# Attention units reordered across token stacks: new plan, more PV products sharing the score banks, weight splits moved to later units

A Trainium2 kernel in raw Bass, reviewed for correctness before it was run.

## The reference

~~~python
import numpy as np
import jax
import jax.numpy as jnp
def _softmax(x, axis=-1):
    return jax.nn.softmax(x, axis=axis)
def _gelu(x):
    return jax.nn.gelu(x, approximate=True)
def _silu(x):
    return jax.nn.silu(x)
def _sigmoid(x):
    return jax.nn.sigmoid(x)
def _layernorm(x, axis=-1, eps=1e-05):
    m = jnp.mean(x, axis=axis, keepdims=True)
    v = jnp.var(x, axis=axis, keepdims=True)
    return (x - m) / jnp.sqrt(v + eps)
def _scatter_add(tgt, idx, src, axis=0):
    return tgt.at[idx].add(src)
def _segment_sum(src, seg, n):
    return jax.ops.segment_sum(src, seg, n)
kernel_name = 'mk_audio_tower_d1_tok_audfeat1024_r4_b59509'
def setup_inputs(seed: int=0):
    np.random.seed(seed)
    _w = jnp.asarray
    def _rec_inputs():
        import jax
        import jax.numpy as jnp
        _rk = jax.random.key(seed)
        x = -0.000494162 + 1.00033 * jax.random.normal(jax.random.fold_in(_rk, 1), (64, 1, 750), jnp.float32)
        return x
    x = _rec_inputs()
    def _L0_tok_setup():
        import jax, jax.numpy as jnp
        import numpy as np
        from jax import lax
        B, C_IN, L = (8, 1, 120000)
        DIMS, HEAD = (256, 16)
        HEAD_DIM = DIMS // HEAD
        GROUPS = DIMS // 8
        def _conv1d(x, w, b, stride, pad, groups=1):
            y = lax.conv_general_dilated(x, w, window_strides=(stride,), padding=[(pad, pad)], dimension_numbers=('NCH', 'OIH', 'NCH'), feature_group_count=groups)
            return y + b[None, :, None]
        def _gelu(v):
            return jax.nn.gelu(v, approximate=False)
        key = jax.random.key(seed)
        ks = jax.random.split(key, 12)
        s = 0.02
        inp = {'x': jax.random.normal(ks[0], (B, C_IN, L), dtype=jnp.float32), 'w1': jax.random.normal(ks[1], (DIMS // 8, C_IN, 15), dtype=jnp.float32) * s, 'b1': jnp.zeros((DIMS // 8,), dtype=jnp.float32), 'w2': jax.random.normal(ks[2], (DIMS // 4, DIMS // 8, 7), dtype=jnp.float32) * s, 'b2': jnp.zeros((DIMS // 4,), dtype=jnp.float32), 'w3': jax.random.normal(ks[3], (DIMS, DIMS // 4, 9), dtype=jnp.float32) * s, 'b3': jnp.zeros((DIMS,), dtype=jnp.float32), 'w4': jax.random.normal(ks[4], (DIMS, DIMS // GROUPS, 3), dtype=jnp.float32) * s, 'b4': jnp.zeros((DIMS,), dtype=jnp.float32), 'w5': jax.random.normal(ks[5], (DIMS, DIMS, 1), dtype=jnp.float32) * s, 'b5': jnp.zeros((DIMS,), dtype=jnp.float32), 'rope_freqs': 1.0 / 50.0 ** (jnp.arange(0, HEAD_DIM, 2, dtype=jnp.float32) / HEAD_DIM), 'norm_w': jnp.ones((DIMS,), dtype=jnp.float32)}
        return inp
    _L0_tok_all = _L0_tok_setup()
    _L0_tok_in = {k: v for k, v in _L0_tok_all.items() if k in ('w1', 'b1', 'w2', 'b2', 'w3', 'b3', 'w4', 'b4', 'w5', 'b5', 'rope_freqs', 'norm_w')}
    del _L0_tok_all
    def _L0_attn_setup():
        import jax, jax.numpy as jnp
        import numpy as np
        HEADS = 32
        DIM_HEAD = 32
        EPS = 1e-06
        key = jax.random.key(seed)
        k1, k2, k3 = jax.random.split(key, 3)
        b, n, dim = (2, 512, 256)
        x = jax.random.normal(k1, (b, n, dim), dtype=jnp.float32)
        w_qkv = jax.random.normal(k2, (dim, 3 * HEADS * DIM_HEAD), dtype=jnp.float32) * dim ** (-0.5)
        w_out = jax.random.normal(k3, (HEADS * DIM_HEAD, dim), dtype=jnp.float32) * dim ** (-0.5)
        b_out = jnp.zeros((dim,), dtype=jnp.float32)
        ln_gamma = jnp.ones((dim,), dtype=jnp.float32)
        ln_beta = jnp.zeros((dim,), dtype=jnp.float32)
        return {'x': x, 'w_qkv': w_qkv, 'w_out': w_out, 'b_out': b_out, 'ln_gamma': ln_gamma, 'ln_beta': ln_beta}
    _L0_attn_all = _L0_attn_setup()
    _L0_attn_in = {k: v for k, v in _L0_attn_all.items() if k in ('w_qkv', 'w_out', 'b_out', 'ln_gamma', 'ln_beta')}
    del _L0_attn_all
    def _L0_ffn_setup():
        import jax, jax.numpy as jnp
        import numpy as np
        TOP_K = 2
        key = jax.random.key(seed)
        kx, kg, k1, k2 = jax.random.split(key, 4)
        B, T, D, E, H = (4, 256, 256, 8, 512)
        x = jax.random.normal(kx, (B, T, D), dtype=jnp.float32)
        Wg = jax.random.normal(kg, (D, E), dtype=jnp.float32) * 0.02
        W1 = jax.random.normal(k1, (E, D, H), dtype=jnp.float32) * 0.02
        W2 = jax.random.normal(k2, (E, H, D), dtype=jnp.float32) * 0.02
        return {'x': x, 'Wg': Wg, 'W1': W1, 'W2': W2}
    _L0_ffn_all = _L0_ffn_setup()
    _L0_ffn_in = {k: v for k, v in _L0_ffn_all.items() if k in ('Wg', 'W1', 'W2')}
    del _L0_ffn_all
    return {'x': x, 'L0_tok_w1': _L0_tok_in['w1'], 'L0_tok_b1': _L0_tok_in['b1'], 'L0_tok_w2': _L0_tok_in['w2'], 'L0_tok_b2': _L0_tok_in['b2'], 'L0_tok_w3': _L0_tok_in['w3'], 'L0_tok_b3': _L0_tok_in['b3'], 'L0_tok_w4': _L0_tok_in['w4'], 'L0_tok_b4': _L0_tok_in['b4'], 'L0_tok_w5': _L0_tok_in['w5'], 'L0_tok_b5': _L0_tok_in['b5'], 'L0_tok_rope_freqs': _L0_tok_in['rope_freqs'], 'L0_tok_norm_w': _L0_tok_in['norm_w'], 'L0_attn_w_qkv': _L0_attn_in['w_qkv'], 'L0_attn_w_out': _L0_attn_in['w_out'], 'L0_attn_b_out': _L0_attn_in['b_out'], 'L0_attn_ln_gamma': _L0_attn_in['ln_gamma'], 'L0_attn_ln_beta': _L0_attn_in['ln_beta'], 'L0_ffn_Wg': _L0_ffn_in['Wg'], 'L0_ffn_W1': _L0_ffn_in['W1'], 'L0_ffn_W2': _L0_ffn_in['W2']}
def reference(x, L0_tok_w1, L0_tok_b1, L0_tok_w2, L0_tok_b2, L0_tok_w3, L0_tok_b3, L0_tok_w4, L0_tok_b4, L0_tok_w5, L0_tok_b5, L0_tok_rope_freqs, L0_tok_norm_w, L0_attn_w_qkv, L0_attn_w_out, L0_attn_b_out, L0_attn_ln_gamma, L0_attn_ln_beta, L0_ffn_Wg, L0_ffn_W1, L0_ffn_W2):
    import jax
    import jax.numpy as jnp
    def _L0_tok_ref(x, w1, b1, w2, b2, w3, b3, w4, b4, w5, b5, rope_freqs, norm_w):
        import jax, jax.numpy as jnp
        import numpy as np
        from jax import lax
        B, C_IN, L = (8, 1, 120000)
        DIMS, HEAD = (256, 16)
        HEAD_DIM = DIMS // HEAD
        GROUPS = DIMS // 8
        def _conv1d(x, w, b, stride, pad, groups=1):
            y = lax.conv_general_dilated(x, w, window_strides=(stride,), padding=[(pad, pad)], dimension_numbers=('NCH', 'OIH', 'NCH'), feature_group_count=groups)
            return y + b[None, :, None]
        def _gelu(v):
            return jax.nn.gelu(v, approximate=False)
        h = _gelu(_conv1d(x, w1, b1, stride=8, pad=7))
        h = _gelu(_conv1d(h, w2, b2, stride=4, pad=3))
        h = _gelu(_conv1d(h, w3, b3, stride=5, pad=4))
        h = _gelu(_conv1d(h, w4, b4, stride=1, pad=1, groups=GROUPS))
        h = _gelu(_conv1d(h, w5, b5, stride=1, pad=0))
        h = jnp.transpose(h, (0, 2, 1))
        Bb, T, D = h.shape
        xh = h.reshape(Bb, T, HEAD, HEAD_DIM).transpose(0, 2, 1, 3)
        t = jnp.arange(T, dtype=jnp.float32)
        ang = t[:, None] * rope_freqs[None, :]
        cos, sin = (jnp.cos(ang), jnp.sin(ang))
        xp = xh.reshape(Bb, HEAD, T, HEAD_DIM // 2, 2)
        xr, xi = (xp[..., 0], xp[..., 1])
        out_r = xr * cos - xi * sin
        out_i = xr * sin + xi * cos
        xh = jnp.stack([out_r, out_i], axis=-1).reshape(Bb, HEAD, T, HEAD_DIM)
        h = xh.transpose(0, 2, 1, 3).reshape(Bb, T, D)
        ms = jnp.mean(h * h, axis=-1, keepdims=True)
        return h * jax.lax.rsqrt(ms + 1e-08) * norm_w
    def _L0_attn_ref(x, w_qkv, w_out, b_out, ln_gamma, ln_beta):
        import jax, jax.numpy as jnp
        import numpy as np
        HEADS = 32
        DIM_HEAD = 32
        EPS = 1e-06
        b, n, dim = x.shape
        scale = DIM_HEAD ** (-0.5)
        qkv = x @ w_qkv
        qkv = qkv.reshape(b, n, 3, HEADS, DIM_HEAD)
        qkv = jnp.transpose(qkv, (2, 0, 3, 1, 4))
        q, k, v = (qkv[0], qkv[1], qkv[2])
        dots = jnp.einsum('bhnd,bhmd->bhnm', q, k) * scale
        attn = jax.nn.softmax(dots, axis=-1)
        out = jnp.einsum('bhnm,bhmd->bhnd', attn, v)
        out = jnp.transpose(out, (0, 2, 1, 3)).reshape(b, n, HEADS * DIM_HEAD)
        out = out @ w_out + b_out
        mu = jnp.mean(out, axis=-1, keepdims=True)
        var = jnp.mean((out - mu) ** 2, axis=-1, keepdims=True)
        out = (out - mu) / jnp.sqrt(var + EPS) * ln_gamma + ln_beta
        return out
    def _L0_ffn_ref(x, Wg, W1, W2):
        import jax, jax.numpy as jnp
        import numpy as np
        TOP_K = 2
        B, T, D = x.shape
        E = W1.shape[0]
        logits = jnp.einsum('btd,de->bte', x, Wg)
        probs = jax.nn.softmax(logits, axis=-1)
        top_w, top_i = jax.lax.top_k(probs, TOP_K)
        top_w = top_w / (jnp.sum(top_w, axis=-1, keepdims=True) + 1e-08)
        N = B * T
        oh = jax.nn.one_hot(top_i.reshape(N, TOP_K), E, dtype=x.dtype)
        combine = jnp.sum(oh * top_w.reshape(N, TOP_K)[..., None], axis=1)
        xt = x.reshape(N, D)
        h = jnp.einsum('td,edh->teh', xt, W1)
        h = jnp.square(jax.nn.relu(h))
        y = jnp.einsum('teh,ehd->ted', h, W2)
        out = jnp.einsum('te,ted->td', combine, y)
        return out.reshape(B, T, D)
    h = _L0_tok_ref(x, L0_tok_w1, L0_tok_b1, L0_tok_w2, L0_tok_b2, L0_tok_w3, L0_tok_b3, L0_tok_w4, L0_tok_b4, L0_tok_w5, L0_tok_b5, L0_tok_rope_freqs, L0_tok_norm_w)
    h = h + _L0_attn_ref(_layernorm(h, axis=-1), L0_attn_w_qkv, L0_attn_w_out, L0_attn_b_out, L0_attn_ln_gamma, L0_attn_ln_beta)
    h = h + _L0_ffn_ref(_layernorm(h, axis=-1), L0_ffn_Wg, L0_ffn_W1, L0_ffn_W2)
    return h
_drawn_inputs = setup_inputs
def setup_inputs(seed=0):
    import zlib
    import numpy as np
    out = dict(_drawn_inputs(seed))
    spreads = {'L0_tok_b1': (0.0, 0.8),
     'L0_tok_b2': (0.0, 0.8),
     'L0_tok_b3': (0.0, 0.8),
     'L0_tok_b4': (0.0, 0.535),
     'L0_tok_b5': (0.0, 0.1),
     'L0_tok_norm_w': (1.0, 0.2),
     'L0_attn_b_out': (0.0, 0.1),
     'L0_attn_ln_gamma': (1.0, 0.2),
     'L0_attn_ln_beta': (0.0, 0.1)}
    factors = {'x': 8.0,
     'L0_tok_w1': 8.0,
     'L0_tok_w2': 8.0,
     'L0_tok_w3': 8.0,
     'L0_tok_w4': 6.597,
     'L0_ffn_Wg': 2.984}
    for name, (base, spread) in spreads.items():
        noise = np.random.default_rng([zlib.crc32(name.encode()), seed]).standard_normal(out[name].shape)
        drawn = base * np.exp(spread * noise) if base else spread * noise
        out[name] = jnp.asarray(drawn.astype(out[name].dtype))
    for name, factor in factors.items():
        out[name] = (out[name] * factor).astype(out[name].dtype)
    return out
~~~

## The kernel before

This version passed the check below.

Parts that the change does not touch are left out, as marked.

~~~python
from contextlib import ExitStack
import concourse.bass as bass
from concourse import mybir
F32 = mybir.dt.float32
F32R = mybir.dt.float32r
BF16 = mybir.dt.bfloat16
ALU = mybir.AluOpType
ACT = mybir.ActivationFunctionType
AX = mybir.AxisListType
P = 128
CLIPS = 64
FRAMES = 5
DIM = 256
KC = DIM // P
HEADS, HEAD_DIM = 32, 32
INNER = HEADS * HEAD_DIM
HC = INNER // P
EXPERTS, HIDDEN = 8, 512
HK = HIDDEN // P
Q4 = 4
GROUP_CLIPS = 6
GT = GROUP_CLIPS * FRAMES
GROUPS = -(-CLIPS // GROUP_CLIPS)
STACKS = -(-GROUPS // Q4)
SLOTS = STACKS * P
TOK = GROUPS * GT
FULL_GROUPS = CLIPS // GROUP_CLIPS
REST_CLIPS = CLIPS - FULL_GROUPS * GROUP_CLIPS
C1, K1, S1, PAD1 = 32, 15, 8, 7
PER = 4
WINDOW = S1 * (PER - 1) + K1
L1 = 94
BLOCKS = 24
C2, K2, PAD2 = 64, 7, 3
L2 = 24
C3, K3, S3, PAD3 = 256, 9, 5, 4
PAIRS = (K3 + 1) // 2
H2_COLS = PAD3 + L2 + 1
BANK = 512
C1_STEP = BANK // CLIPS
C_PARTS = BLOCKS // C1_STEP
PAIR_COUNT = HC // 2
UNITS = STACKS * PAIR_COUNT
DEPTH = 3
SCOLS = 2 * GT
PROJ_BANK = 4
SHARED_PV = 3
OUT_BANK = (7, 7, 0)
TURN_BANK = (3, 2, 7)
UP_BANK = (1, 2, 3, 0)
WARM = (5, 3, 24, 12, 4, 4)
POOL_STORES = (1,)
RAW_SLOTS, SPLIT_SLOTS = 4, 3
ECOLS = KC * HIDDEN + HK * DIM
PIECES = 4
PIECE = ECOLS // PIECES
SCALE = float(HEAD_DIM) ** -0.5
PI = 3.14159265358979
TWO_PI_HI, TWO_PI_MID, TWO_PI_LO = 6.28125, 1.9353071693331003e-03, 1.025271e-11
ROUNDER = 12582912.0
LN_EPS, RMS_EPS, ATT_EPS, TOP_EPS = 1e-5, 1e-8, 1e-6, 1e-8
COL_B1, COL_B2, COL_B3, COL_B4, COL_FRAME, COL_FREQ, COL_PHASE, COL_SIGN, SMALL = 0, 1, 2, 4, 6, 7, 39, 71, 103
ROW_NORM, ROW_BOUT, ROW_GAMMA, ROW_BETA, ROW_B5, ROWS = range(6)
def unit_of(u):
    s, p = divmod(u, PAIR_COUNT)
    return s, p, min(Q4, GROUPS - Q4 * s)
def build(nc, xw, small, w2, w3, w45, rows, consts, w_qkv, w_out, W1, W2, out):
    with ExitStack() as ctx:
        def sb(name, shape, dt=F32, life=ctx):
            return life.enter_context(nc.sbuf_tensor(name, shape, dt))
        def sem(name):
            return ctx.enter_context(nc.semaphore(name))
        with ExitStack() as conv:
            xw_s = sb("xw_s", [WINDOW, P + BLOCKS * CLIPS], life=conv)
            w2_s = sb("w2_s", [P, 2, C2], life=conv)
            w3_s = sb("w3_s", [P, PAIRS, C3], life=conv)
            w45_s = sb("w45_s", [P, KC * 3 * P + KC * DIM], life=conv)
            h1 = sb("h1", [P, (BLOCKS + 1) * CLIPS], life=conv)
            h2 = sb("h2", [P, H2_COLS, CLIPS], life=conv)
            h3 = sb("h3", [P, KC, FRAMES + 2, CLIPS], life=conv)
            h4 = sb("h4", [P, KC, SLOTS], life=conv)
        raw = sb("raw", [P, RAW_SLOTS, ECOLS])
        w4_s = w45_s[:, 0:KC * 3 * P].rearrange("p (m j o) -> p m j o", m=KC, j=3)
        w5_s = w45_s[:, KC * 3 * P:].rearrange("p (k o) -> p k o", k=KC)
        sb("conv_rest", [P, 1280])
        with ExitStack() as early:
            qkv_raw = sb("qkv_raw", [P, KC, 3 * INNER], life=early)
        att_hi = sb("att_hi", [P, HC, SLOTS], F32R)
# ... lines 89 to 130 left out
        hb = sb("hb", [P, STACKS, DIM])
        prob = sb("prob", [P, DEPTH, Q4 * 2, 32])
        probT = sb("probT", [P, DEPTH, Q4 * 2, 32])
        smax = sb("smax", [P, DEPTH, Q4 * 2])
        ssum = sb("ssum", [P, DEPTH, Q4 * 2])
        gate_hi = sb("gate_hi", [P, KC, EXPERTS], F32R)
        gate_lo = sb("gate_lo", [P, KC, EXPERTS], F32R)
# ... lines 138 to 146 left out
        ps = ctx.enter_context(nc.psum_tensor("ps", [P, 8, BANK], F32))
# ... lines 148 to 167 left out
        xn_ready, xT_mm, xT_high, xT_low = sem("xn_ready"), sem("xT_mm"), sem("xT_high"), sem("xT_low")
        raw_low_pool = sem("raw_low_pool")
        qkv_high, qkv_low, qkv_low_pool = sem("qkv_high"), sem("qkv_low"), sem("qkv_low_pool")
        proj_mm, proj_out = sem("proj_mm"), sem("proj_out")
        score_mm, s_max, s_shift, s_exp = sem("score_mm"), sem("s_max"), sem("s_shift"), sem("s_exp")
        s_sum, s_inv, s_norm, s_turn = sem("s_sum"), sem("s_inv"), sem("s_norm"), sem("s_turn")
        pv_mm, att_high, att_low, att_zero = sem("pv_mm"), sem("att_high"), sem("att_low"), sem("att_zero")
        out_mm, out_bias = sem("out_mm"), sem("out_bias")
        ln_scaled, hb_ready = sem("ln_scaled"), sem("hb_ready")
        raw_high, raw_low = sem("raw_high"), sem("raw_low")
        gate_mm, g_step, g_exp, comb_ready = sem("gate_mm"), sem("g_step"), sem("g_exp"), sem("comb_ready")
        up_mm, relu_done, sq_done = sem("up_mm"), sem("relu_done"), sem("sq_done")
        hid_high, hid_low = sem("hid_high"), sem("hid_low")
        down_mm, mixed = sem("down_mm"), sem("mixed")
        stored, stored_pool = sem("stored"), sem("stored_pool")
        def v(s, *halves):
            return ("project", [("v", s, half) for half in halves])
        def qk(p, first=0, end=4):
            return ("project", [(kind, hc) for hc in (2 * p, 2 * p + 1) for kind in "qk"][first:end])
        plan = [v(0, 0), ("turn 1", 1), v(0, 1), ("turn 1", 2), qk(0),
                ("scores", 0), qk(1),
                ("scores", 1), qk(2),
                ("scores", 2), qk(3, 0, 2), ("pv", 0), qk(3, 2, 4),
                ("scores", 3), v(1, 0), ("pv", 1), v(1, 1),
                ("scores", 4), v(2, 0), ("pv", 2), v(2, 1),
                ("scores", 5), ("pv", 3),
                ("scores", 6), ("pv", 4),
                ("scores", 7), ("out", 0),
                ("scores", 8), ("residual", 0), ("pv", 5),
                ("scores", 9), ("normalize", 0), ("pv", 6),
                ("scores", 10), ("pv", 7),
                ("scores", 11), ("pv", 8), ("finish", 11), ("out", 1), ("pv", 9), ("residual", 1), ("turn 2", 0),
                ("pv", 10), ("normalize", 1), ("pv", 11), ("turn 2", 1), ("out", 2)]
        items = [it for what, some in plan if what == "project" for it in some]
        item_at = {it: i for i, it in enumerate(items)}
        def done_before(kind, step):
            return sum(what == kind for what, _ in plan[:plan.index(step)])
        piece_order = [4, 5, 0, 2, 1, 3]
        DVE_LOW = 4
        def piece_of(it):
            if it[0] == "v":
                return 4 + it[2]
            return (0 if it[0] == "q" else 2) + it[1] // 4
        split_after = {u: [] for u in range(UNITS)}
        for n in range(PIECES * (1 + SPLIT_SLOTS)):
            split_after[n if n < PIECES else PIECES + 1 + (n - PIECES) // 2].append(divmod(n, PIECES))
        def for_pool(j, piece):
            return 1 <= j <= SPLIT_SLOTS and piece % 2 == 1
        def low_count(j, pieces, of_pool):
            order = [divmod(n, PIECES) for n in range(PIECES * j + pieces)]
            return sum(for_pool(*it) == of_pool for it in order)
        def steps_of(u):
            at = plan.index(("scores", u))
            end = plan.index(("scores", u + 1)) if u + 1 < UNITS else len(plan)
            return plan[at + 1:end]
        def moving(x, kc, first=0, end=GROUPS):
            return x[:, kc, :].rearrange("p (g t) -> p g t", t=32)[:, first:end, 0:GT]
        def down_at(e, s):
            if e == EXPERTS - 1:
                return ps[:, (6, 7, 0)[s], 0:DIM]
            return ps[:, 4 + 2 * (e % 2) + s // 2, DIM * (s % 2):DIM * (s % 2) + DIM]
        def pads(x):
            g = x.rearrange("p n (g t) -> p n g t", t=32)
            return g[:, :, 0:GROUPS, GT:], g[:, :, GROUPS, :]
        def product(pe, dst, pairs):
            for i, ((w_hi, w_lo), (x_hi, x_lo)) in enumerate(pairs):
                pe.matmul(dst, w_hi, x_hi, start=(i == 0), stop=False)
                pe.matmul(dst, w_hi, x_lo, start=False, stop=False)
                last = pe.matmul(dst, w_lo, x_hi, start=False, stop=(i == len(pairs) - 1))
            return last
        def att_copy(dst, u):
            s, p, quads = unit_of(u)
            base = 0 if u < SHARED_PV else PROJ_BANK
            d = dst[:, 2 * p:2 * p + 2, P * s:P * (s + 1)].rearrange("p c (q i) -> p q c i", q=Q4)
            a = ps[:, base:base + Q4, 0:SCOLS].rearrange("p q (c t) -> p q c t", t=GT)
            return d[:, 0:quads, :, 0:GT], a[:, 0:quads]
        out_rows = out.rearrange("b t d -> (b t) d")
        block = ctx.enter_context(nc.Block())
        @block.sync
        def _(sp):
            for c in range(C_PARTS):
                a = slice(P + BANK * c if c else 0, P + BANK * (c + 1))
                sp.dma_start(xw_s[:, a], xw[:, a]).then_inc(ld_x[c], 16)
                if c == 0:
# ... lines 252 to 265 left out
            for j in range(EXPERTS + 1):
                slot = j % RAW_SLOTS
                if j >= RAW_SLOTS:
                    sp.wait_ge(raw_high, PIECES * (j - RAW_SLOTS + 1))
                    sp.wait_ge(raw_low, low_count(j - RAW_SLOTS, PIECES, False))
                    if j > RAW_SLOTS:
                        sp.wait_ge(raw_low_pool, low_count(j - RAW_SLOTS, PIECES, True))
                if j == 0:
                    sp.dma_start(raw[:, slot, :].rearrange("p (k d) -> p k d", k=HC),
# ... lines 275 to 279 left out
                sp.dma_start(raw[:, slot, KC * HIDDEN:].rearrange("p (k n) -> p k n", k=HK),
                             W2[e].rearrange("(k p) n -> p k n", p=P)).then_inc(ld_raw[slot], 16)
            for g in range(GROUPS):
                s, q = divmod(g, Q4)
                if q in POOL_STORES:
                    continue
                sp.wait_ge(mixed, STACKS * (EXPERTS - 1) + s + 1)
                n = min(GT, CLIPS * FRAMES - GT * g)
                sp.dma_start(out_rows[GT * g:GT * g + n, :], h[32 * q:32 * q + n, s, :]).then_inc(stored, 16)
            by_pool = sum(g % Q4 in POOL_STORES for g in range(GROUPS))
            sp.wait_ge(stored, 16 * (GROUPS - by_pool))
            sp.wait_ge(stored_pool, 16 * by_pool)
        @block.tensor
        def _(pe):
# ... lines 294 to 316 left out
            for m in range(KC):
                for j in range(PAIRS):
                    k = P if 2 * j + 1 < K3 else C2
                    x = h2[0:k, 2 * j:2 * j + S3 * (FRAMES - 1) + 1:S3, :]
                    mm = pe.matmul(ps[:, 6 + m, 0:FRAMES * CLIPS], w3_s[0:k, j, P * m:P * (m + 1)], x,
# ... lines 322 to 335 left out
            for s in range(STACKS):
# ... lines 337 to 339 left out
                mm.then_inc(conv5_mm, 1)
            def turn(n, s, bank):
                pe.wait_ge(xn_ready, STACKS * n + s + 1)
                for k in range(KC):
# ... lines 344 to 348 left out
            def project(some):
                for it in some:
                    i = item_at[it]
                    piece = piece_order.index(piece_of(it)) + 1
                    pe.wait_ge(qkv_high, piece)
                    if piece <= DVE_LOW:
                        pe.wait_ge(qkv_low, piece)
                    else:
                        pe.wait_ge(qkv_low_pool, piece - DVE_LOW)
                    if i >= 4:
                        pe.wait_ge(proj_out, i - 3)
                    bank = PROJ_BANK + i % 4
                    if it[0] == "v":
                        _, s, half = it
                        at = 2 * INNER + half * BANK
                        mm = product(pe, ps[:, bank, :],
                                     [((xT_hi[:, k, P * s:P * (s + 1)], xT_lo[:, k, P * s:P * (s + 1)]),
                                       (qkv_hi[:, k, at:at + BANK], qkv_lo[:, k, at:at + BANK])) for k in range(KC)])
                    else:
                        at = (0 if it[0] == "q" else INNER) + it[1] * P
                        mm = product(pe, ps[:, bank, 0:TOK],
                                     [((qkv_hi[:, k, at:at + P], qkv_lo[:, k, at:at + P]),
                                       (moving(xT_hi, k), moving(xT_lo, k))) for k in range(KC)])
                    mm.then_inc(proj_mm, 1)
            def scores(u):
                s, p, quads = unit_of(u)
                if s == 0:
                    pe.wait_ge(proj_out, item_at[("k", 2 * p + 1)] + 1)
                if u >= 1:
                    pe.wait_ge(s_shift, u)
                shared = min(SHARED_PV, done_before("pv", ("scores", u)))
                if shared and u <= SHARED_PV + 2:
                    pe.wait_ge(att_high, shared)
                    pe.wait_ge(att_low, shared)
                for b in range(Q4):
                    pe.matmul(ps[:, b, 0:SCOLS], maskq_s[32 * b:32 * b + GROUP_CLIPS, :],
                              maskk_s[32 * b:32 * b + GROUP_CLIPS, :], start=True, stop=True)
                for hcl in range(2):
                    for q in range(quads):
                        g = Q4 * s + q
                        for b in range(Q4):
                            rows_ = slice(32 * b, 32 * b + 32)
                            mm = pe.matmul(ps[32 * q:32 * q + GT, b, GT * hcl:GT * (hcl + 1)],
                                           qT[rows_, 2 * p + hcl, GT * g:GT * (g + 1)],
                                           kT[rows_, 2 * p + hcl, GT * g:GT * (g + 1)],
                                           start=False, stop=True, skip_group_check=True)
                mm.then_inc(score_mm, 1)
            def pv(u):
                s, p, quads = unit_of(u)
                pe.wait_ge(s_turn, u + 1)
                if p == 0:
                    pe.wait_ge(proj_out, item_at[("v", s, 1)] + 1)
                if quads == Q4 and done_before("out", ("pv", u)):
                    pe.wait_ge(out_bias, done_before("out", ("pv", u)))
                if u < SHARED_PV:
                    pe.wait_ge(s_shift, done_before("scores", ("pv", u)))
                elif u == SHARED_PV:
                    pe.wait_ge(proj_out, len(items))
                else:
                    pe.wait_ge(att_high, u)
                    pe.wait_ge(att_low, u)
                base = 0 if u < SHARED_PV else PROJ_BANK
                for hcl in range(2):
                    for b in range(Q4):
                        head = 4 * (2 * p + hcl) + b
                        for q in range(quads):
                            mm = pe.matmul(ps[32 * b:32 * b + 32, base + q, GT * hcl:GT * (hcl + 1)],
                                           v_s[32 * q:32 * q + GT, s, 32 * head:32 * head + 32],
                                           probT[32 * q:32 * q + GT, u % DEPTH, 2 * b + hcl, 0:GT],
                                           start=True, stop=True)
                mm.then_inc(pv_mm, 1)
            def out_project(s):
                pe.wait_ge(att_high, PAIR_COUNT * (s + 1))
                pe.wait_ge(att_low, PAIR_COUNT * (s + 1))
                if s == 0:
                    pe.wait_ge(raw_high, PIECES)
                    pe.wait_ge(raw_low, PIECES)
                if s < STACKS - 1:
                    with_quad_3 = min(done_before("pv", ("out", s)), (GROUPS // Q4) * PAIR_COUNT)
                    pe.wait_ge(att_high, with_quad_3)
                    pe.wait_ge(att_low, with_quad_3)
                else:
                    pe.wait_ge(s_shift, UNITS)
                a = slice(P * s, P * (s + 1))
                product(pe, ps[:, OUT_BANK[s], 0:DIM],
                        [((att_hi[:, hc, a], att_lo[:, hc, a]), (wout_hi[:, hc, :], wout_lo[:, hc, :]))
                         for hc in range(HC)]).then_inc(out_mm, 1)
            pe.wait_ge(ld_consts, 16)
            keep_warm(WARM[2], 7)
            turn(0, 0, 0)
            keep_warm(WARM[3], 7)
            split_ready(1)
            for what, arg in plan:
                if what == "turn 1":
                    turn(0, arg, arg)
                elif what == "project":
                    if arg[0] == ("q", 0):
                        split_ready(STACKS)
                    if arg[0][0] == "v":
                        split_ready(arg[0][1] + 1)
                    project(arg)
                elif what == "scores":
                    if arg == 0:
                        pe.wait_ge(const_ready, 2)
                    scores(arg)
                elif what == "pv":
                    pv(arg)
                elif what == "turn 2":
                    if arg == 0:
                        pe.wait_ge(s_shift, UNITS)
                    turn(1, arg, TURN_BANK[arg])
                elif what == "out":
                    out_project(arg)
            def up(e, first=0, end=GROUPS):
                pe.wait_ge(raw_high, PIECES * (e + 1) + PIECES // 2)
                pe.wait_ge(raw_low, low_count(e + 1, PIECES // 2, False))
                pe.wait_ge(raw_low_pool, low_count(e + 1, PIECES // 2, True))
                slot = e % SPLIT_SLOTS
                last = first > 0
                for m in range(HK):
# ... lines 469 to 474 left out
                    for k in range(KC):
                        at = k * HIDDEN + P * m
                        x = [t[:, k, 32 * first:] if last else moving(t, k, first, end) for t in (xT_hi, xT_lo)]
                        pairs.append(((exp_hi[:, slot, at:at + P], exp_lo[:, slot, at:at + P]), x))
                    mm = product(pe, ps[:, UP_BANK[n % 4], GT * first:GT * first + P if last else GT * end], pairs)
                    if end == GROUPS:
                        mm.then_inc(up_mm, 1)
            def gate(s):
# ... lines 483 to 486 left out
            def down(e):
                pe.wait_ge(hid_high, HK * (e + 1))
                pe.wait_ge(hid_low, HK * (e + 1))
                if e >= 2:
                    pe.wait_ge(mixed, STACKS * (e - 1))
                pe.wait_ge(raw_high, PIECES * (e + 2))
                pe.wait_ge(raw_low, low_count(e + 1, PIECES, False))
                pe.wait_ge(raw_low_pool, low_count(e + 1, PIECES, True))
                slot = e % SPLIT_SLOTS
                for s in range(STACKS):
                    pairs = []
                    for k in range(HK):
                        at = KC * HIDDEN + k * DIM
                        n = HK * (e % 2) + k
                        pairs.append(((hid_hi[:, n, P * s:P * (s + 1)], hid_lo[:, n, P * s:P * (s + 1)]),
                                      (exp_hi[:, slot, at:at + DIM], exp_lo[:, slot, at:at + DIM])))
                    product(pe, down_at(e, s), pairs).then_inc(down_mm, 1)
            split_ready(STACKS + 2)
            up(0, 0, 2 * Q4)
            pe.wait_ge(gate_split, 2)
            gate(0)
            gate(1)
            keep_warm(WARM[4], 5)
            pe.wait_ge(out_bias, 2)
            turn(1, 2, TURN_BANK[2])
            keep_warm(WARM[5], 5)
            split_ready(STACKS + 3)
            up(0, 2 * Q4, GROUPS)
            gate(2)
            for e in range(EXPERTS):
# ... lines 517 to 522 left out
        def _(act):
# ... lines 524 to 565 left out
            def copy_out(some):
                for it in some:
# ... lines 568 to 572 left out
                    else:
                        dst, src = (qT if it[0] == "q" else kT)[:, it[1], :], ps[:, bank, 0:TOK]
                    act.activation(dst, src, ACT.Copy).then_inc(proj_out, 1)
            def exponentials(u):
                act.wait_ge(s_shift, u + 1)
                e = prob[:, u % DEPTH, :, 0:GT]
                act.activation(e, e, ACT.Exp, scale=SCALE).then_inc(s_exp, 1)
            def attended(u):
# ... lines 581 to 583 left out
                dst, src = att_copy(att_hi, u)
                act.activation(dst, src, ACT.Copy).then_inc(att_high, 1)
            def split(j, piece):
                act.wait_ge(ld_raw[j % RAW_SLOTS], 32 * (j // RAW_SLOTS + 1))
                if j >= 1:
                    if j <= SPLIT_SLOTS:
                        act.wait_ge(proj_mm, len(items))
                    else:
                        act.wait_ge(down_mm, STACKS * (j - SPLIT_SLOTS))
# ... lines 593 to 613 left out
            for e in range(EXPERTS):
                for m in range(HK):
# ... lines 616 to 621 left out
                    if e == 0:
                        act.activation(relu[:, n % 2, ahead:].rearrange("p (g t) -> p g t", t=GT),
                                       ps[:, UP_BANK[n % 4], ahead:ahead + P].rearrange("p (g t) -> p g t", t=32)
                                       [:, 0:GROUPS - 2 * Q4, 0:GT], ACT.Relu)
                    act.activation(relu[:, n % 2, 0:ahead], ps[:, UP_BANK[n % 4], 0:ahead], ACT.Relu).then_inc(relu_done, 1)
                    act.wait_ge(relu_done, n + 1)
                    if e >= 2:
                        act.wait_ge(down_mm, STACKS * (e - 1))
                    if n == 0:
                        act.wait_ge(pad_zero, 5)
                    dst = hid_hi[:, n % (2 * HK), :].rearrange("p (g t) -> p g t", t=32)[:, 0:GROUPS, 0:GT]
                    act.activation(dst, relu[:, n % 2, :].rearrange("p (g t) -> p g t", t=GT), ACT.Square)\
                       .then_inc(hid_high, 1)
# ... lines 635 to 637 left out
                if e >= 1 and e + 3 <= EXPERTS:
                    for piece in range(PIECES):
                        split(e + 3, piece)
        @block.gpsimd
        def _(pool):
# ... lines 643 to 667 left out
            def ln_root(kind, s):
                pool.wait_ge(mv_ready[kind], s + 1)
                inverse_root(kind, s, mv[:, kind - 1, s, 1:2], 1.0, ATT_EPS if kind == 2 else LN_EPS)
            rms_root(0)
            rms_root(1)
# ... lines 673 to 679 left out
            pool.wait_ge(qkv_low, DVE_LOW)
            pool.wait_ge(qkv_low_pool, len(piece_order) - DVE_LOW)
            for x in (att_hi, att_lo):
                for pad in pads(x[:].bitcast(F32)):
# ... lines 684 to 687 left out
            def normed(u):
                pool.wait_ge(s_inv, u + 1)
                e = prob[:, u % DEPTH, :, 0:GT]
                pool.tensor_tensor(e, e, ssum[:, u % DEPTH, :, None].broadcast_to([P, Q4 * 2, GT]), ALU.mult)\
                    .then_inc(s_norm, 1)
            def split(j, piece):
                a = slice(PIECE * piece, PIECE * (piece + 1))
                slot = (j - 1) % SPLIT_SLOTS
                pool.wait_ge(raw_high, PIECES * j + piece + 1)
                pool.tensor_tensor(exp_lo[:, slot, a], raw[:, j % RAW_SLOTS, a], exp_hi[:, slot, a].bitcast(F32),
                                   ALU.subtract).then_inc(raw_low_pool, 1)
            for u in range(UNITS):
                if u:
                    normed(u - 1)
                    for j, piece in split_after[u - 1]:
                        if for_pool(j, piece):
                            split(j, piece)
                for what, arg in steps_of(u):
                    if what == "out" and arg < STACKS - 1:
                        ln_root(2, arg)
                    elif what == "residual":
                        ln_root(3, arg)
                    elif what == "finish":
                        normed(arg)
            pool.wait_ge(pv_mm, UNITS)
            for x in (hid_hi, hid_lo):
                for pad in pads(x[:].bitcast(F32)):
                    ms = pool.memset(pad, 0.0)
            ms.then_inc(pad_zero, 1)
            ln_root(2, 2)
            ln_root(3, 2)
            for n in range(HK * EXPERTS):
                pool.wait_ge(relu_done, n + 1)
                if n >= 2:
                    pool.wait_ge(hid_low, n - 1)
                pool.tensor_tensor(sq[:, n % 2, :], relu[:, n % 2, :], relu[:, n % 2, :], ALU.mult).then_inc(sq_done, 1)
            for g in range(GROUPS):
                s, q = divmod(g, Q4)
                if q in POOL_STORES:
                    pool.wait_ge(mixed, STACKS * (EXPERTS - 1) + s + 1)
                    n = min(GT, CLIPS * FRAMES - GT * g)
                    pool.dma_start(out_rows[GT * g:GT * g + n, :], h[32 * q:32 * q + n, s, :]).then_inc(stored_pool, 16)
        @block.vector
        def _(dve):
            dve.memset(zeros[:], 0.0).then_inc(zeros_ready, 1)
            dve.memset(h1[64:P, BLOCKS * CLIPS:], 0.0).then_inc(end_zero, 1)
            dve.wait_ge(ld_small, 16)
            phase = small_s[:, COL_PHASE:COL_PHASE + 32]
            n_angle = [0]
            def angle_step(ins):
                n_angle[0] += 1
# ... lines 739 to 748 left out
            angle_step(dve.tensor_tensor(ang[:, 3, :], ang[:, 4, :], phase, ALU.add))
            angle_step(dve.tensor_scalar(ang[:, 5, :], ang[:, 3, :], 3.1415925, -3.1415925, ALU.min, ALU.max))
            def round_qkv(n):
                a = slice(BANK * piece_order[n], BANK * (piece_order[n] + 1))
# ... lines 753 to 794 left out
            def moments(kind, s, src, ready, count):
# ... lines 796 to 798 left out
                dve.bn_aggr(mv[:, kind - 1, s, :], stats[:, s, :]).then_inc(mv_ready[kind], 1)
            def normalize(kind, s):
                dve.wait_ge(root[kind], s + 1)
                dve.wait_ge(mv_ready[kind], s + 1)
# ... lines 803 to 820 left out
            turned(0, 0, 0)
            normalize(1, 1)
            rms(2)
            moments(1, 2, h, h_ready, 3)
            turned(0, 1, 1)
            normalize(1, 2)
            turned(0, 2, 2)
            dve.tensor_copy(gate_hi[:], gate_s).then_inc(gate_split, 1)
            dve.wait_ge(gate_split, 1)
            dve.tensor_tensor(gate_lo[:], gate_s, gate_hi[:].bitcast(F32), ALU.subtract).then_inc(gate_split, 1)
            def top(u):
                dve.wait_ge(score_mm, u + 1)
                src = ps[:, 0:Q4, 0:SCOLS].rearrange("p b (c t) -> p b c t", t=GT)
                dve.tensor_reduce(smax[:, u % DEPTH].rearrange("p (b c) -> p b c", b=Q4), src, AX.X, ALU.max).then_inc(s_max, 1)
            def shift(u):
                dve.wait_ge(s_max, u + 1)
                if u == 0:
                    dve.wait_ge(prob_zero, 1)
                if u >= DEPTH:
                    dve.wait_ge(s_turn, u - DEPTH + 1)
                src = ps[:, 0:Q4, 0:SCOLS].rearrange("p b (c t) -> p b c t", t=GT)
                m = smax[:, u % DEPTH].rearrange("p (b c) -> p b c", b=Q4)
                dst = prob[:, u % DEPTH].rearrange("p (b c) t -> p b c t", b=Q4)[:, :, :, 0:GT]
                dve.tensor_tensor(dst, src, m[:, :, :, None].broadcast_to([P, Q4, 2, GT]), ALU.subtract).then_inc(s_shift, 1)
            def sums(u):
                dve.wait_ge(s_exp, u + 1)
# ... lines 847 to 856 left out
            def attended(u):
                dve.wait_ge(att_high, u + 1)
                (dst, src), (hi, _) = att_copy(att_lo, u), att_copy(att_hi, u)
                dve.tensor_tensor(dst, src, hi.bitcast(F32), ALU.subtract).then_inc(att_low, 1)
            def split(j, piece):
                dve.wait_ge(raw_high, PIECES * j + piece + 1)
                a = slice(PIECE * piece, PIECE * (piece + 1))
                if j == 0:
                    dst, hi = wout_lo[:].rearrange("p k d -> p (k d)"), wout_hi[:].rearrange("p k d -> p (k d)")
                else:
                    dst, hi = exp_lo[:, (j - 1) % SPLIT_SLOTS, :], exp_hi[:, (j - 1) % SPLIT_SLOTS, :]
                dve.tensor_tensor(dst[:, a], raw[:, j % RAW_SLOTS, a], hi[:, a].bitcast(F32), ALU.subtract)\
                   .then_inc(raw_low, 1)
            def biased(s):
# ... lines 871 to 873 left out
                moments(2, s, x5, out_bias, s + 1)
            def residual(s):
                dve.wait_ge(mv_ready[2], s + 1)
                dve.scalar_tensor_tensor(out=ropa[:, s, :], in0=x5[:, s, :], scalar=mv[:, 1, s, 0:1],
# ... lines 878 to 883 left out
                moments(3, s, h, h_ready, STACKS + s + 1)
            for u in range(UNITS):
                top(u)
                if u >= 1:
                    sums(u - 1)
                shift(u)
                if u >= 1:
                    inverse(u - 1)
                    for j, piece in split_after[u - 1]:
                        if not for_pool(j, piece):
                            split(j, piece)
                    turn_probs(u - 1)
                for what, arg in steps_of(u):
                    if what == "pv":
                        attended(arg)
                    elif what == "out" and arg < STACKS - 1:
                        biased(arg)
                    elif what == "residual":
                        residual(arg)
                    elif what == "normalize":
                        normalize(3, arg)
                    elif what == "turn 2":
                        turned(1, arg, TURN_BANK[arg])
                    elif what == "finish":
                        sums(arg)
                        inverse(arg)
                        turn_probs(arg)
            biased(2)
            residual(2)
            normalize(3, 2)
            turned(1, 2, TURN_BANK[2])
            def gate():
                n_gate = [0]
                def step(ins):
                    n_gate[0] += 1
                    ins.then_inc(g_step, 1)
                    dve.wait_ge(g_step, n_gate[0])
                def wide(x):
                    return x[:, :, None].broadcast_to([P, STACKS, EXPERTS])
                dve.wait_ge(gate_mm, STACKS)
                step(dve.tensor_copy(logit[:].rearrange("p s e -> p (s e)"), ps[:, 6, 0:STACKS * EXPERTS]))
                step(dve.tensor_reduce(gmax[:], logit[:], AX.X, ALU.max))
                step(dve.tensor_tensor(logit[:], logit[:], wide(gmax), ALU.subtract))
                dve.wait_ge(g_exp, 1)
                step(dve.tensor_reduce(gsum[:], logit[:], AX.X, ALU.add))
                step(dve.reciprocal(gsum[:], gsum[:]))
                probs = gprob[:, :, 0:EXPERTS]
                step(dve.tensor_tensor(probs, logit[:], wide(gsum), ALU.mult))
                for s in range(STACKS):
# ... lines 933 to 942 left out
            def low_parts(e):
                for m in range(HK):
# ... lines 945 to 947 left out
                    if n == 0:
                        dve.wait_ge(pad_zero, 5)
                    hi, lo = (x[:, n % (2 * HK), :].rearrange("p (g t) -> p g t", t=32)[:, 0:GROUPS, 0:GT]
                              for x in (hid_hi, hid_lo))
                    dve.tensor_tensor(lo, sq[:, n % 2, :].rearrange("p (g t) -> p g t", t=GT), hi.bitcast(F32),
                                      ALU.subtract).then_inc(hid_low, 1)
            def mix(e):
                for s in range(STACKS):
                    dve.wait_ge(down_mm, STACKS * e + (s if e == EXPERTS - 1 else max(s, 1)) + 1)
                    if e:
                        dve.wait_ge(mixed, STACKS * (e - 1) + s + 1)
# ... lines 959 to 963 left out
            for e in range(EXPERTS):
# ... lines 965 to 967 left out
                if e + 4 <= EXPERTS:
                    for piece in range(PIECES):
                        split(e + 4, piece)
_OUT = ((CLIPS, FRAMES, DIM), "float32")
def kernel(**inputs):
# ... lines 973 to 990 left out
    small[:, COL_SIGN:COL_SIGN + 32] = np.concatenate([np.ones(16, f), np.tile(np.array([-1.0, 1.0], f), 8)])
    mask_q, mask_k = np.zeros((P, P), f), np.zeros((P, SCOLS), f)
    for b in range(Q4):
        for c in range(GROUP_CLIPS):
            mask_q[32 * b + c] = (slot % 32 < GT) & (slot % 32 // FRAMES == c)
            mask_k[32 * b + c] = np.where(np.arange(SCOLS) % GT // FRAMES == c, 0.0, -2.0 ** 100)
    small[:, COL_B1] = np.tile(a["L0_tok_b1"], PER)
# ... lines 998 to 1000 left out
    small[:, COL_FREQ:COL_FREQ + 32] = np.tile(np.repeat(a["L0_tok_rope_freqs"], 2), 2)
# ... lines 1002 to 1027 left out
    for name, value in arrays.items():
        sent[f"in_{name}"] = np.ascontiguousarray(value)
        args.append(nc.dram_tensor(f"in_{name}", value.shape, mybir.dt.from_np(value.dtype), kind="ExternalInput").ap())
    out = nc.dram_tensor("out_tokens", _OUT[0], mybir.dt.from_np(np.dtype(_OUT[1])), kind="ExternalOutput").ap()
# ... lines 1032 to 1034 left out
~~~

## The change

The change replaces the stack-by-stack order of the twelve attention units with an explicit `UNIT_LIST` that interleaves stacks 0 and 1. The query and key projections for the later head pairs can then be spread between score and PV steps instead of being issued in a burst. More PV products (`SHARED_PV = 5`) use the score banks while the projections still hold banks 4 to 7. The expert weight splits move to later units, with a tail after the loops, and the waits that assumed stack-major order are restated through `units_until`.

~~~diff
--- before.py
+++ after.py
@@ -39,13 +39,14 @@
 BANK = 512
 C1_STEP = BANK // CLIPS
 C_PARTS = BLOCKS // C1_STEP
 PAIR_COUNT = HC // 2
-UNITS = STACKS * PAIR_COUNT
+UNIT_LIST = [(0, 0), (0, 1), (1, 0), (1, 1), (0, 2), (1, 2), (0, 3), (1, 3), (2, 0), (2, 1), (2, 2), (2, 3)]
+UNITS = len(UNIT_LIST)
 DEPTH = 3
 SCOLS = 2 * GT
 PROJ_BANK = 4
-SHARED_PV = 3
+SHARED_PV = 5
 OUT_BANK = (7, 7, 0)
 TURN_BANK = (3, 2, 7)
 UP_BANK = (1, 2, 3, 0)
 WARM = (5, 3, 24, 12, 4, 4)
@@ -61,10 +62,12 @@
 LN_EPS, RMS_EPS, ATT_EPS, TOP_EPS = 1e-5, 1e-8, 1e-6, 1e-8
 COL_B1, COL_B2, COL_B3, COL_B4, COL_FRAME, COL_FREQ, COL_PHASE, COL_SIGN, SMALL = 0, 1, 2, 4, 6, 7, 39, 71, 103
 ROW_NORM, ROW_BOUT, ROW_GAMMA, ROW_BETA, ROW_B5, ROWS = range(6)
 def unit_of(u):
-    s, p = divmod(u, PAIR_COUNT)
+    s, p = UNIT_LIST[u]
     return s, p, min(Q4, GROUPS - Q4 * s)
+def units_until(s):
+    return UNIT_LIST.index((s, PAIR_COUNT - 1)) + 1
 def build(nc, xw, small, w2, w3, w45, rows, consts, w_qkv, w_out, W1, W2, out):
     with ExitStack() as ctx:
         def sb(name, shape, dt=F32, life=ctx):
             return life.enter_context(nc.sbuf_tensor(name, shape, dt))
@@ -185,20 +188,20 @@
         def qk(p, first=0, end=4):
             return ("project", [(kind, hc) for hc in (2 * p, 2 * p + 1) for kind in "qk"][first:end])
         plan = [v(0, 0), ("turn 1", 1), v(0, 1), ("turn 1", 2), qk(0),
                 ("scores", 0), qk(1),
-                ("scores", 1), qk(2),
-                ("scores", 2), qk(3, 0, 2), ("pv", 0), qk(3, 2, 4),
-                ("scores", 3), v(1, 0), ("pv", 1), v(1, 1),
-                ("scores", 4), v(2, 0), ("pv", 2), v(2, 1),
-                ("scores", 5), ("pv", 3),
-                ("scores", 6), ("pv", 4),
-                ("scores", 7), ("out", 0),
-                ("scores", 8), ("residual", 0), ("pv", 5),
-                ("scores", 9), ("normalize", 0), ("pv", 6),
-                ("scores", 10), ("pv", 7),
-                ("scores", 11), ("pv", 8), ("finish", 11), ("out", 1), ("pv", 9), ("residual", 1), ("turn 2", 0),
-                ("pv", 10), ("normalize", 1), ("pv", 11), ("turn 2", 1), ("out", 2)]
+                ("scores", 1), v(1, 0, 1),
+                ("scores", 2), qk(2, 0, 1), ("pv", 0), qk(2, 1, 2),
+                ("scores", 3), qk(2, 2, 3), ("pv", 1), qk(2, 3, 4),
+                ("scores", 4), qk(3, 0, 1), ("pv", 2), qk(3, 1, 2),
+                ("scores", 5), qk(3, 2, 3), ("pv", 3), qk(3, 3, 4),
+                ("scores", 6), v(2, 0), ("pv", 4), v(2, 1),
+                ("scores", 7), ("pv", 5),
+                ("scores", 8), ("pv", 6),
+                ("scores", 9), ("out", 0), ("pv", 7),
+                ("scores", 10), ("pv", 8), ("residual", 0), ("out", 1),
+                ("scores", 11), ("pv", 9), ("normalize", 0), ("finish", 11), ("residual", 1), ("pv", 10),
+                ("turn 2", 0), ("normalize", 1), ("pv", 11), ("turn 2", 1), ("out", 2)]
         items = [it for what, some in plan if what == "project" for it in some]
         item_at = {it: i for i, it in enumerate(items)}
         def done_before(kind, step):
             return sum(what == kind for what, _ in plan[:plan.index(step)])
@@ -209,9 +212,9 @@
                 return 4 + it[2]
             return (0 if it[0] == "q" else 2) + it[1] // 4
         split_after = {u: [] for u in range(UNITS)}
         for n in range(PIECES * (1 + SPLIT_SLOTS)):
-            split_after[n if n < PIECES else PIECES + 1 + (n - PIECES) // 2].append(divmod(n, PIECES))
+            split_after[n if n < PIECES else min(UNITS - 1, 6 + (n - PIECES + 1) // 2)].append(divmod(n, PIECES))
         def for_pool(j, piece):
             return 1 <= j <= SPLIT_SLOTS and piece % 2 == 1
         def low_count(j, pieces, of_pool):
             order = [divmod(n, PIECES) for n in range(PIECES * j + pieces)]
@@ -371,10 +374,9 @@
                                        (moving(xT_hi, k), moving(xT_lo, k))) for k in range(KC)])
                     mm.then_inc(proj_mm, 1)
             def scores(u):
                 s, p, quads = unit_of(u)
-                if s == 0:
-                    pe.wait_ge(proj_out, item_at[("k", 2 * p + 1)] + 1)
+                pe.wait_ge(proj_out, item_at[("k", 2 * p + 1)] + 1)
                 if u >= 1:
                     pe.wait_ge(s_shift, u)
                 shared = min(SHARED_PV, done_before("pv", ("scores", u)))
                 if shared and u <= SHARED_PV + 2:
@@ -395,9 +397,9 @@
                 mm.then_inc(score_mm, 1)
             def pv(u):
                 s, p, quads = unit_of(u)
                 pe.wait_ge(s_turn, u + 1)
-                if p == 0:
+                if u != SHARED_PV:
                     pe.wait_ge(proj_out, item_at[("v", s, 1)] + 1)
                 if quads == Q4 and done_before("out", ("pv", u)):
                     pe.wait_ge(out_bias, done_before("out", ("pv", u)))
                 if u < SHARED_PV:
@@ -417,15 +419,15 @@
                                            probT[32 * q:32 * q + GT, u % DEPTH, 2 * b + hcl, 0:GT],
                                            start=True, stop=True)
                 mm.then_inc(pv_mm, 1)
             def out_project(s):
-                pe.wait_ge(att_high, PAIR_COUNT * (s + 1))
-                pe.wait_ge(att_low, PAIR_COUNT * (s + 1))
+                pe.wait_ge(att_high, units_until(s))
+                pe.wait_ge(att_low, units_until(s))
                 if s == 0:
                     pe.wait_ge(raw_high, PIECES)
                     pe.wait_ge(raw_low, PIECES)
                 if s < STACKS - 1:
-                    with_quad_3 = min(done_before("pv", ("out", s)), (GROUPS // Q4) * PAIR_COUNT)
+                    with_quad_3 = min(done_before("pv", ("out", s)), units_until(GROUPS // Q4 - 1))
                     pe.wait_ge(att_high, with_quad_3)
                     pe.wait_ge(att_low, with_quad_3)
                 else:
                     pe.wait_ge(s_shift, UNITS)
@@ -713,8 +715,11 @@
             for x in (hid_hi, hid_lo):
                 for pad in pads(x[:].bitcast(F32)):
                     ms = pool.memset(pad, 0.0)
             ms.then_inc(pad_zero, 1)
+            for j, piece in split_after[UNITS - 1]:
+                if for_pool(j, piece):
+                    split(j, piece)
             ln_root(2, 2)
             ln_root(3, 2)
             for n in range(HK * EXPERTS):
                 pool.wait_ge(relu_done, n + 1)
@@ -907,8 +912,11 @@
                     elif what == "finish":
                         sums(arg)
                         inverse(arg)
                         turn_probs(arg)
+            for j, piece in split_after[UNITS - 1]:
+                if not for_pool(j, piece):
+                    split(j, piece)
             biased(2)
             residual(2)
             normalize(3, 2)
             turned(1, 2, TURN_BANK[2])
~~~

## The check

The check is the build for the chip, then a run in the instruction-level simulator with its race detector on. The run must end, and the outputs must be finite and agree with the reference within bounds. The ways it can end:

A. it passes
B. a data race: two accesses to the same memory (SBUF, PSUM or DRAM) that nothing orders, a PSUM bank conflict among them
C. a semaphore race: a wait that different increments can meet, or an increment or clear that is not ordered with a wait and can change what the wait sees
D. deadlock or hang: instructions wait on each other for ever, whether the build finds the cycle, the simulator stops, or the run times out
E. NaN or inf turns up in an output or on the way
F. wrong values: finite, but they differ from the reference by more than the check allows
G. a read of memory that was never written or still holds another tile's data, or an access out of bounds
H. the build refuses the kernel: no space, an operand or instruction that the hardware rules do not allow, or a check of the builder such as low-precision accumulation
I. the chip stops the program with an error

## The review, before the run

**Unit order and projections.** The plan yields 22 items: v00, v01, q0..k3 (2–9), v10, v11 (10, 11), q4..k7 (12–19), v20, v21 (20, 21).
- `scores(u)` now always waits for `item_at[("k", 2 * p + 1)] + 1`. Unit 4 (0,2) needs 16 copies and unit 6 (0,3) needs 20. Both last items are issued just before those scores.
- `pv` waits for `("v", s, 1)` in every unit but 5. Unit 5 waits for `len(items)`, which is stronger.
- Item i takes bank 4 + i%4 after `proj_out >= i - 3`. Safe.

**Banks 0–3.** These are shared by scores and PV 0..4.
- PV u follows scores u+2 and waits `s_shift` u+3, so `top` and `shift` have finished reading.
- Scores 3..7 see 1..5 earlier PVs and wait for that many `att_high` and `att_low`.
- The guard `u <= SHARED_PV + 2` covers scores 7, the last that needs it.
- All five shared units have four quads, and `att_copy` picks its base by the same test.
- The mask matmul still restarts each bank, so the interleaved PV groups do not disturb the score accumulation.

**Banks 4–7.** PV 5 waits for all 22 copies. Later PVs wait `att_high`/`att_low` >= u.

**Bank 7.** This is the tightest sequence.
- `out 0` comes after PV 6 and waits for 7 attended units: `units_until(0)` = 7 and `with_quad_3` = min(7, 8).
- PV 7 has four quads and waits `out_bias` 1, so `biased(0)` has read bank 7.
- `out 1` waits for 8 attended units, so PV 7 is out of bank 7.
- PV 8..11 have three quads and use banks 4–6 only.
- `turn 2` on stack 2 waits `out_bias` 2. Same-bank overlap between engines, the collision the Trainium skill's PSUM page describes, is excluded.
- `out 2` and the stack 0 and 1 turns use banks 0, 3 and 2 after `s_shift` 12.

**Prob slots.** PV lag is two units for PV 0 to 9. `turn_probs(u)` at DVE loop u+1 needs PV u−3 out of its `probT` slot, and that PV sits in the steps of u−1. `finish 11` needs PV 8, issued in unit 10. `shift` keeps its `s_turn` wait.

**Weight splits.** The new mapping is [6]: (1,0); [7]: (1,1),(1,2); [8]: (1,3),(2,0); [9]: (2,1),(2,2); [10]: (2,3),(3,0); [11]: (3,1),(3,2),(3,3).
- The vector and Pool loops read `split_after[u - 1]`, so key 11 would be lost. The added tails run it: (3,2) on vector, (3,1) and (3,3) on Pool.
- Totals are 10 for `raw_low` and 6 for `raw_low_pool`, matching `low_count(3, 4, ...)`, in unchanged order.
- ACT's first expert split, in unit 6, waits `proj_mm` 22. PE reaches v21 there needing only `proj_out` 18, `s_turn` 5 and `s_shift` 7. None of these needs ACT to have passed that split.

**Cycles at the end.**
- Pool order stays out 0, residual 0, out 1, residual 1, so `ln_root` and `moments` keep their old sequence.
- Vector runs normalize 0, finish, residual 1, attended 10, turned 0, normalize 1, attended 11. PE runs PV 9, PV 10, turn 0, PV 11, turn 1, out 2. Every wait points to something earlier.
- Pool's tail delays `ln_root(2, 2)` until `raw_high` 16. That needs ACT's splits, which do not need `residual(2)`.

**Numerics.** Each unit does the same arithmetic and each output sums the same eight chunks. Stack 2 still runs last, and its unused quadrant sees only the mask.

**Least trusted place.** ACT's unit loop is among the left-out lines. It must consume `split_after[u]` for u = 11. If it used u−1, `raw_high` would stop at 13 and the vector and Pool tails would hang. The vector and Pool lag of one unit, with no ACT edit, fits a loop that uses u.

A 86%, B 4%, C 1%, D 5%, E 0.5%, F 2%, G 1%, H 0.3%, I 0.2%.

Forecast: A

## The result

The version passed the check.

## Which parts matter

Each of these was run through the same check:

- the change without its part at lines 375 to 399 (from `if s == 0:`) of the kernel before: passed the check
- the change without its part at lines 421 to 427 (from `pe.wait_ge(att_high, PAIR_COUNT * (s + 1))`) of the kernel before: passed the check

## Why

The version passed. Two runs, each with one part left out, also passed; each shows a group of restated waits that this order does not need.

**Waits that program order already gives.** One run reverted both `scores` and `pv` guards to `if s == 0:` and `if p == 0:`.
- In `UNIT_LIST`, (0, p) precedes (1, p) and (2, p) for every p. The tensor engine has therefore already waited for `("k", 2 * p + 1)` when a later stack needs it.
- The first unit of each stack has p = 0, so its `pv` waits for `("v", s, 1)` before the stack's other products.
- The new waits are redundant in this order. The `scores` wait could matter in a list where (1, p) came before (0, p), and the `pv` wait in one where a stack's first unit had another p than 0 (not run).

**`out_project`.** The other run restored `PAIR_COUNT * (s + 1)` and `(GROUPS // Q4) * PAIR_COUNT`.
- For stack 0 the old first wait is 4, too few by itself, because (0, 3) is unit 6 and 7 attended units are needed.
- `with_quad_3` still gives min(7, 8) = 7, since seven `pv` steps precede `("out", 0)`.
- Stacks 1 and 2 get 8 and 12 either way. The restated counts therefore change nothing in this plan.

**`SHARED_PV = 5`.** Projections hold banks 4 to 7 until item 21, `v(2, 1)`, which the tensor engine issues after `pv(4)`.
- The first PV product in those banks is `pv(5)`, which waits `pe.wait_ge(proj_out, len(items))`, that is 22, after all items are issued.
- With 3 left in place, `pv(3)` would wait for 22 copies with only items 0 to 18 issued. Item 19 stands behind it on the same engine, so this would deadlock (not run).
- In banks 0 to 3, `pv(u)` waits `s_shift` u + 3. Scores 3 to 7 wait for 1 to 5 attended copies, and the guard `u <= SHARED_PV + 2` ends exactly at 7.

**Bank 7.** `out 0`, `pv(7)` and `out 1` follow each other there.
- `pv(7)` has four quads and waits `out_bias` 1. `out 1` has no `out_bias` wait of its own and is covered by that one through program order.
- It also waits 8 attended units, so `pv(7)`'s results have left the bank.
- Had `pv(7)` been placed before `out 0`, units 8 to 11 with three quads would skip the guard. Nothing printed would then order `out 1` after `biased(0)` (not run).

**Weight splits.** The new mapping fills key 11 with (3,1), (3,2), (3,3), while vector and Pool loops read `split_after[u - 1]` and stop at 10.
- The two tails run key 11 and bring the totals to 10 for `raw_low` and 6 for `raw_low_pool`.
- Without the Pool tail, `raw_low_pool` would stop at 4. `up(2)` waits for `low_count(3, 2, True)` = 5 and would hang (not run).
- The order within each semaphore stays that of n, so each count still names the same pieces.

**What is not settled.** The scalar engine's unit loop and `turn_probs` are left out, and `biased` in part. The finished run implies that the scalar engine splits the pieces of key 11: the vector and Pool tails wait for `raw_high` 15, 14 and 16, and the stack-2 steps stand behind them. Neither the tails, `SHARED_PV` nor the plan was left out in a run, so their necessity rests on the counts above.

## On a chip

The pass does not show that the new order is faster, nor that results on silicon stay within the bounds. The Trainium skill's "PSUM — Partial Sum Buffer" page says that two engines in one bank and quadrant at once raise an error and can give wrong data; semaphore waits, some of them in lines left out, and each engine's program order keep them apart here, and no chip run is shown.

## The review in hindsight

The forecast was right. The deciding steps were the counts: 22 projection items against the first product in banks 4 to 7, 7 and 8 attended units before the two output projections in bank 7, and the split mapping with key 11, which the loops would have missed without the tails. It also rightly named the left-out scalar loop as the place that could not be closed from the text, and the pass now closes it.

Two small flaws did no harm. The review says the tensor engine reaches v21 "needing only `proj_out` 18, `s_turn` 5 and `s_shift` 7". `scores(6)`, which stands before it, also waits for 20 copies and 4 attended units; these belong to earlier steps, so the conclusion holds. The review also lists the new `scores` and `pv` guards without noting that the old ones already suffice in this order, as the run with the old guards shows.

## What to carry to other kernels

When a schedule list is reordered, recompute every wait that encoded the old order, and then ask whether an earlier wait on the same engine already covers it; here either of two rewritten groups of waits could go back to the old form, one at a time, and the check still passed. When items are mapped to later steps, compare the largest key with the last index each consuming loop reads. When a bank's user has no wait of its own, find the earlier step on the same engine that carries the wait, and see whether the new order keeps it there.
